# A change to a kernel

A Trainium2 kernel in raw Bass. Each change is traced through the code before it is run; then its result is given, and at the end why.

## The inputs

From the reference program:

~~~python
kernel_name = 'mk_decoder_preln_d4_seqx_r8_66ca7a'
~~~

The reference program's inputs, by name, type and shape:

~~~text
x: float32 [1, 1024, 128]
ctx_1024: float32 [1, 6404, 128]
mask_SxS_bc0: bool [1024, 1024]
mask_BxSxS2_if1: int32 [1, 1024, 6404]
mask_BxS2_bk0: bool [1, 6404]
mask_BxS2_if0: int32 [1, 6404]
L0_attn_Wq: float32 [128, 128]
L0_attn_Wk: float32 [32, 128]
L0_attn_Wv: float32 [32, 128]
L0_attn_Wp: float32 [128, 128]
L0_attn_q_gain: float32 [16]
L0_xattn_Wq: float32 [128, 128]
L0_xattn_Wk: float32 [128, 128]
L0_xattn_Wv: float32 [128, 128]
L0_xattn_hist_W: float32 [128, 256]
L0_xattn_hist_b: float32 [256]
L0_xattn_hist_ln_g: float32 [256]
L0_xattn_hist_ln_b: float32 [256]
L0_xattn_ctx_W1: float32 [256, 64]
L0_xattn_ctx_b1: float32 [64]
L0_xattn_ctx_W2: float32 [64, 1]
L0_xattn_ctx_b2: float32 [1]
L0_xattn_kg_W1: float32 [256, 128]
L0_xattn_kg_b1: float32 [128]
L0_xattn_kg_ln_g: float32 [128]
L0_xattn_kg_ln_b: float32 [128]
L0_xattn_kg_W2: float32 [128, 144]
L0_xattn_kg_b2: float32 [144]
L0_xattn_proj_W: float32 [128, 128]
L0_xattn_proj_b: float32 [128]
L0_ffn_Wg: float32 [128, 8]
L0_ffn_W1: float32 [8, 128, 256]
L0_ffn_W2: float32 [8, 256, 128]
L1_attn_time_decay: float32 [128]
L1_attn_time_first: float32 [128]
L1_attn_time_mix_k: float32 [1, 1, 128]
L1_attn_time_mix_v: float32 [1, 1, 128]
L1_attn_time_mix_r: float32 [1, 1, 128]
L1_attn_W_key: float32 [128, 128]
L1_attn_W_value: float32 [128, 128]
L1_attn_W_receptance: float32 [128, 128]
L1_attn_W_output: float32 [128, 128]
L1_xattn_Wq: float32 [128, 128]
L1_xattn_Wk: float32 [128, 128]
L1_xattn_Wv: float32 [128, 128]
L1_xattn_Wo: float32 [128, 128]
L1_xattn_bo: float32 [128]
L1_ffn_W1: float32 [128, 512]
L1_ffn_b1: float32 [512]
L1_ffn_W2: float32 [512, 128]
L1_ffn_b2: float32 [128]
L2_attn_w_qkv: float32 [384, 128]
L2_attn_w_out: float32 [128, 128]
L2_attn_b_out: float32 [128]
L2_attn_proj: float32 [8, 16, 128]
L2_xattn_q_w: float32 [128, 128]
L2_xattn_q_b: float32 [128]
L2_xattn_kv_w: float32 [128, 256]
L2_xattn_kv_b: float32 [256]
L2_xattn_proj_w: float32 [128, 128]
L2_xattn_proj_b: float32 [128]
L2_ffn_gate_w: bfloat16 [32, 128]
L2_ffn_bias: float32 [32]
L2_ffn_W1: bfloat16 [32, 128, 64]
L2_ffn_W3: bfloat16 [32, 128, 64]
L2_ffn_W2: bfloat16 [32, 64, 128]
L2_ffn_sw1: bfloat16 [64, 128]
L2_ffn_sw3: bfloat16 [64, 128]
L2_ffn_sw2: bfloat16 [128, 64]
L3_attn_Wq: float32 [4, 128, 128]
L3_attn_Wk: float32 [4, 128, 128]
L3_attn_Wv: float32 [4, 128, 128]
L3_attn_Wg: float32 [4, 128, 128]
L3_attn_Wo: float32 [4, 128, 128]
L3_attn_W1: float32 [4, 128, 256]
L3_attn_W2: float32 [4, 256, 128]
L3_attn_ln_scale: float32 [128]
L3_attn_ln_bias: float32 [128]
L3_attn_gn_scale: float32 [4, 128]
L3_attn_gn_bias: float32 [4, 128]
L3_xattn_Wk: float32 [128, 128]
L3_xattn_bk: float32 [128]
L3_xattn_Wv: float32 [128, 128]
L3_xattn_bv: float32 [128]
L3_xattn_Wq: float32 [128, 128]
L3_xattn_bq: float32 [128]
L3_xattn_Woff: float32 [80, 128]
L3_xattn_boff: float32 [80]
L3_xattn_Wo: float32 [128, 128]
L3_xattn_bo: float32 [128]
L3_ffn_W1: float32 [8, 128, 512]
L3_ffn_b1: float32 [8, 512]
L3_ffn_W2: float32 [8, 512, 128]
L3_ffn_b2: float32 [8, 128]
~~~

## The kernel

This version passes the check below. Parts that the changes do not touch are left out, as marked.

~~~python
from contextlib import ExitStack
import concourse.bass as bass
from concourse import mybir
P = 128
T = 1024
NT = T // P
D = 128
H = 16
HD = D // H
S = 6404
KT = (S + P - 1) // P
SP = KT * P
BANK = 512
NBANK = 8
# ... lines 15 to 28 left out
    def __init__(self, eng, sem, base=0):
        self.eng, self.sem, self.base, self.n = eng, sem, base, 0
# ... lines 31 to 44 left out
    def sb(self, name, shape, dt=F32):
        return self.ctx.enter_context(self.nc.sbuf_tensor(self.unique(name), shape, dt))
    def sem(self, name):
        sem = self.nc.alloc_semaphore(self.unique(name))
        Stage.used.append(sem)
        return sem
# ... lines 51 to 70 left out
    def sb(self, name, shape, dt=F32):
        return self.ctx.enter_context(self.nc.sbuf_tensor(name, shape, dt))
# ... lines 73 to 77 left out
def setup(k, need):
# ... lines 79 to 83 left out
    with Stage(nc) as s:
# ... lines 85 to 113 left out
        def _(dve):
# ... lines 115 to 127 left out
            for i, (src, dst, r) in enumerate(pieces):
                dve.wait_ge(turned, i + 1)
                nc.vector.tensor_copy(dst, k.ps[0:src.shape[1], i % NBANK, 0:r]).then_inc(kept, 1)
        @block.tensor
        def _(pe):
# ... lines 133 to 135 left out
            for i, (src, dst, r) in enumerate(pieces):
                if i >= NBANK:
                    pe.wait_ge(kept, i - NBANK + 1)
                nc.tensor.transpose(k.ps[0:src.shape[1], i % NBANK, 0:r], src, k.ident[0:r, 0:r]).then_inc(turned, 1)
def normalise(k, affine=None, eps=1e-5, src=None, loads=()):
    nc = k.nc
    x = src or k.x
    with Stage(nc) as s:
        stats = s.sb("stats", [P, NT, 6])
        both = s.sb("both", [P, NT, 2])
# ... lines 146 to 163 left out
        def _(dve):
            for t in range(NT):
                nc.vector.bn_stats(stats[:, t, :], x[:, t, :]).then_inc(order, 1)
            for t in range(NT):
                dve.wait_ge(order, t + 1)
                nc.vector.bn_aggr(both[:, t, :], stats[:, t, :]).then_inc(order, 1)
            dve.wait_ge(order, 2 * NT)
            nc.vector.tensor_scalar(var[:], both[:, :, 1], eps, None, ALU.add).then_inc(var_ready, 1)
# ... lines 172 to 174 left out
            for t in range(NT):
                last = nc.vector.tensor_scalar(k.h[:, t, :], x[:, t, :], both[:, t, 0:1], inv[:, t:t + 1], ALU.subtract, ALU.mult)
# ... lines 177 to 209 left out
def row(k, name, n, at=0):
    return k.dram[name][at:at + n].partition_broadcast(P)
def project(k, srcT, tiles, w, n, dst, bias=None, act=None):
# ... lines 213 to 215 left out
    with Stage(nc) as s:
        product = s.sem("product")
# ... lines 218 to 220 left out
        def _(pe):
            for g, ts in enumerate(groups):
                if g >= NBANK:
                    pe.wait_ge(kept, g - NBANK + 1)
                for j, t in enumerate(ts):
                    last = nc.tensor.matmul(k.ps[:, g % NBANK, j * n:(j + 1) * n], srcT[:, t * P:(t + 1) * P], w,
                                            start=True, stop=True)
                last.then_inc(product, 1)
        @block.vector
        def _(dve):
            for g, ts in enumerate(groups):
                dve.wait_ge(product, g + 1)
                src = k.ps[:, g % NBANK, 0:len(ts) * n].rearrange("p (t n) -> p t n", n=n)
# ... lines 234 to 255 left out
def project_add(k, srcT, w, bias=None):
    nc = k.nc
    with Stage(nc) as s:
        product = s.sem("product")
# ... lines 260 to 262 left out
        def _(pe):
            for b in range(2):
# ... lines 265 to 268 left out
                last.then_inc(product, 1)
        @block.vector
        def _(dve):
            o = InOrder(dve, order)
            for b in range(2):
                part = k.x[:, 4 * b:4 * b + 4, :]
                dve.wait_ge(product, b + 1)
# ... lines 276 to 278 left out
def experts(k, E, F, w1, w2, func, gate=None, b1=None, b2=None, beside=None):
    nc = k.nc
    FC = F // P
    with Stage(nc) as s:
# ... lines 283 to 318 left out
        def _(act):
            for n in range(E * FC):
                e, c = divmod(n, FC)
# ... lines 322 to 371 left out
class MaskRows:
# ... lines 373 to 391 left out
    def sum_quarters(self, act, first, last):
        wide = S // 4
        for n in range(first, last):
            t, j = divmod(n, 4)
# ... lines 396 to 505 left out
        rows = choice_ffn(k, s)
# ... lines 507 to 516 left out
def time_mix_average(k, mixed):
    nc, dr = k.nc, k.dram
    with Stage(nc) as s:
# ... lines 520 to 541 left out
        product = s.sem("product")
# ... lines 543 to 547 left out
        def _(pe):
            for i, n in enumerate(("key", "value", "receptance")):
# ... lines 550 to 553 left out
                last.then_inc(product, 1)
        @block.scalar
        def _(act):
# ... lines 557 to 563 left out
            act.wait_ge(product, 3)
            nc.scalar.activation(kvr[:, 2, :], k.ps[:, 4:6, :].rearrange("p a b -> p (a b)"), ACT.Sigmoid).then_inc(powers, 1)
        @block.vector
        def _(dve):
# ... lines 568 to 582 left out
            for i in range(2):
                dve.wait_ge(product, i + 1)
# ... lines 585 to 608 left out
def linear_attention(k):
    nc, dr = k.nc, k.dram
    HH, HW = 8, 16
    with Stage(nc) as s:
# ... lines 613 to 623 left out
        with Stage(nc) as g:
            product = g.sem("product")
# ... lines 626 to 628 left out
            def _(pe):
                for i in range(2 * HH):
                    last = nc.tensor.matmul(k.ps[:, i // 4, (i % 4) * P:(i % 4 + 1) * P], wrows[:, i, :],
                                            proj[:, i % HH, :], start=True, stop=True)
                    if i % 4 == 3:
                        last.then_inc(product, 1)
                nc.tensor.transpose(k.ps[:, 4, 0:P], vrows[:], k.ident[:]).then_inc(product, 1)
            @block.vector
            def _(dve):
                for b in range(4):
                    dve.wait_ge(product, b + 1)
                    nc.vector.tensor_copy(folded[:, 4 * b:4 * b + 4, :],
                                          k.ps[:, b, :].rearrange("p (i f) -> p i f", f=D)).then_inc(kept, 1)
                dve.wait_ge(product, 5)
# ... lines 643 to 647 left out
        with Stage(nc) as g:
# ... lines 649 to 664 left out
            def _(pe):
                def both(h):
# ... lines 667 to 687 left out
                both(0)
                for h in range(HH):
                    pe.wait_ge(feat_ready, h + 1)
                    if h + 1 < HH:
                        both(h + 1)
# ... lines 693 to 702 left out
            def _(dve):
# ... lines 704 to 706 left out
                both = k.ps[:, 0:4, :].rearrange("p a b -> p (a b)")
                acc = k.ps[:, 6, 0:NT * 32].rearrange("p (t n) -> p t n", n=32)
                def negative(h):
# ... lines 710 to 712 left out
                    nc.vector.tensor_scalar(low[:], both, 0.0, None, ALU.min).then_inc(low_ready, 1)
                def feature(h):
# ... lines 715 to 717 left out
                    nc.vector.scalar_tensor_tensor(out=feat[:, h % 2, :], in0=both, scalar=0.0, in1=low[:],
# ... lines 719 to 751 left out
class LastWeights:
    def __init__(self, k, s):
# ... lines 754 to 759 left out
        ctxz = room[:, 0:SP + P]
        table = s.sb("table", [P, 2, NT, 8])
# ... lines 762 to 783 left out
        loads = [(table[:], dr["c_rot16"]), (within[:], dr["c_within"].rearrange("p h n -> p (h n)")),
# ... lines 785 to 803 left out
        loads += [(bias[:, 0, :], row(k, n + "bk", D)), (bias[:, 1, :], row(k, n + "bv", D)),
                  (ctxz[:, 2:2 + S], k.turned_dram[:, 0:S]), (mask[:, full:full + 1], dr["c_one32"])]
        self.loads, self.ends = loads, ends
        self.bias, self.ctxz = bias, ctxz
        self.line = room[:].rearrange("p (a m c) -> p a m c", a=4, m=HN)
        self.small = (table, within, powers_in, blocks, grow, head_of, ln, gn, bq, bq_col, bo, boff, where, head_row, mask)
# ... lines 810 to 818 left out
def routed_ffn(k, ahead):
# ... lines 820 to 823 left out
    with Stage(nc) as s:
# ... lines 825 to 831 left out
            before = g.sb("before", [P, P])
# ... lines 833 to 910 left out
        with Stage(nc) as g:
# ... lines 912 to 918 left out
            product = g.sem("product")
# ... lines 920 to 927 left out
            def _(pe):
                def up_products(q):
# ... lines 930 to 936 left out
                    if q >= 1:
                        pe.wait_ge(product, q)
# ... lines 939 to 972 left out
            def _(dve):
                for q in range(PAIRS + 1):
# ... lines 975 to 980 left out
                    if q < PAIRS:
                        one.then_inc(product, 1)
                        dve.wait_ge(product, q + 1)
# ... lines 984 to 1002 left out
def context_turned(k, s):
# ... lines 1004 to 1007 left out
    with Stage(nc) as g:
        rows = g.sb("rows", [P, KT, D])
# ... lines 1010 to 1023 left out
        def _(pe):
            for i, ts in enumerate(groups):
# ... lines 1026 to 1030 left out
                if i >= NBANK:
                    pe.wait_ge(kept, i - NBANK + 1)
                for j, t in enumerate(ts):
                    last = nc.tensor.transpose(k.ps[:, i % NBANK, j * P:(j + 1) * P], rows[:, t, :], k.ident[:])
                last.then_inc(turned, 1)
        @block.vector
        def _(dve):
            nc.vector.memset(rows[:, full, :], 0.0).then_inc(zeroed, 1)
            for i, ts in enumerate(groups):
                dve.wait_ge(turned, i + 1)
                nc.vector.tensor_copy(ctxT[:, ts[0] * P:(ts[-1] + 1) * P], k.ps[:, i % NBANK, 0:len(ts) * P]).then_inc(kept, 1)
# ... lines 1042 to 1062 left out
def context_sides(k, ctxT, wk, wv, bk, bv, joins=0, outer=None):
    nc = k.nc
    groups = [range(a, min(a + 4, KT)) for a in range(0, KT, 4)]
    with Stage(nc) as s:
# ... lines 1067 to 1141 left out
        def _(dve):
            dve.wait_ge(ones_set, 2)
            for g, ts in enumerate(groups):
# ... lines 1145 to 1159 left out
                for a in range(2):
# ... lines 1161 to 1164 left out
                    else:
                        both = bv.rearrange("p (h a d) -> p h a d", a=2, d=HD)[:, :, a, :].unsqueeze(1).to_broadcast([P, len(ts), H // 2, HD])
                        nc.vector.tensor_tensor(dst, mine, both, ALU.add).then_inc(values_kept, 1)
# ... lines 1168 to 1209 left out
def soft_ends(k, masked):
    nc = k.nc
    with Stage(nc) as s:
# ... lines 1213 to 1218 left out
        stored = s.sem("stored")
        block = s.block()
        @block.sync
        def _(sp):
# ... lines 1223 to 1226 left out
            sp.dma_start(k.soft_dram, ends[:]).then_inc(stored, 16)
            sp.dma_start(k.apart_dram, apart[:]).then_inc(stored, 16)
            sp.wait_ge(stored, 32)
# ... lines 1230 to 1236 left out
def end_row(k, masked):
    nc, dr = k.nc, k.dram
    full, rest = S // P, S % P
    with Stage(nc) as s:
# ... lines 1241 to 1246 left out
        stored = s.sem("stored")
# ... lines 1248 to 1255 left out
        def _(sp):
# ... lines 1257 to 1262 left out
            sp.dma_start(k.ends_dram, ends16[:]).then_inc(stored, 16)
            sp.wait_ge(stored, 16)
# ... lines 1265 to 1269 left out
RING = 3
# ... lines 1271 to 1317 left out
def cross(k, q, out, mask8=None, maskT=None, there=((), ())):
# ... lines 1319 to 1325 left out
    for e in steps:
        if e[0] == "scores":
            banks = RING
        elif e[0] in ("piece", "queries", "shifted", "sums"):
            ring_at[e] = len(ring_at)
            bank_of[e] = min(range(banks), key=lambda j: (uses[j], j)) if banks > RING else ring_at[e] % RING
# ... lines 1332 to 1336 left out
    for e in bank_of:
        if bank_of[e] >= RING:
# ... lines 1339 to 1341 left out
    with Stage(nc) as s:
# ... lines 1343 to 1354 left out
        nothing = s.sb("nothing", [P, BANK], mybir.dt.uint8)
# ... lines 1356 to 1382 left out
        def ring(e):
            return k.ps[:, (5 + bank_of[e]) % NBANK, :]
# ... lines 1385 to 1486 left out
        def _(pe):
# ... lines 1488 to 1520 left out
            def banks_opened(u):
                for first in range(2):
                    mine = (2 * (u % 2) + first - 5) % NBANK
                    if u < 2 and mine in opened:
                        read_wait(pe, opened[mine])
            def masks(u):
                h, t = divmod(u, KT)
# ... lines 1528 to 1536 left out
            def score(u):
                h, t = divmod(u, KT)
# ... lines 1539 to 1719 left out
def mask_turned(k, mask8, maskT):
# ... lines 1721 to 1723 left out
    with Stage(nc) as s:
# ... lines 1725 to 1728 left out
        stored = s.sem("stored")
        block = s.block()
        def place(i):
            b, m, cs = groups[i]
            return ((later if b else maskT)[:, cs[0]:cs[-1] + 1, m * P:(m + 1) * P],
                    k.ps[:, i % NBANK, 0:len(cs) * P].rearrange("p (c n) -> p c n", n=P))
        @block.tensor
        def _(pe):
            for i, (b, m, cs) in enumerate(groups):
                if i >= NBANK:
                    pe.wait_ge(odd_kept if i % 2 else even_kept, i // 2 - NBANK // 2 + 1)
                for j, c in enumerate(cs):
                    last = nc.tensor.matmul(k.ps[:, i % NBANK, j * P:(j + 1) * P], mask8[:, 4 * b + m, c * P:(c + 1) * P], k.ident16[:],
# ... lines 1742 to 1756 left out
        def _(sp):
            for g, cs in enumerate(fours):
                sp.wait_ge(even_kept, 2 * (g + 1))
                sp.wait_ge(odd_kept, 2 * (g + 1))
                sp.dma_start(k.mask_dram[:, cs[0]:cs[-1] + 1, :].rearrange("p t n -> p (t n)"),
                             later[:, cs[0]:cs[-1] + 1, :].rearrange("p t n -> p (t n)")).then_inc(stored, 16)
            sp.wait_ge(stored, 16 * len(fours))
def cross_attention(k):
    nc, dr = k.nc, k.dram
    with Stage(nc) as s:
# ... lines 1767 to 1769 left out
        wkv = s.sb("wkv", [P, 2 * D])
# ... lines 1771 to 1773 left out
        normalise(k, loads=[(wq[:], dr["L2_xattn_q_w"]), (wkv[:], dr["L2_xattn_kv_w"]), (wo[:], dr["L2_xattn_proj_w"]),
# ... lines 1775 to 1782 left out
        with Stage(nc) as g:
            ctxT = g.sb("ctxT", [P, SP])
            there = context_sides(k, ctxT, wkv[:, 0:D], wkv[:, D:2 * D], key_bias[:], bias[:, 1, :], JOINS, outer)
# ... lines 1786 to 1824 left out
def causal_attend(k, q, keys, values, later, out):
# ... lines 1826 to 1837 left out
    with Stage(nc) as s:
# ... lines 1839 to 1905 left out
        def _(pe):
# ... lines 1907 to 1911 left out
            def piece(e):
                _, h, m, c = e
                p, b = divmod(h, 2)
# ... lines 1915 to 1932 left out
            def score(e):
                _, h, t, a = e
                p, b = divmod(h, 2)
# ... lines 1936 to 1955 left out
            def weigh(e):
                _, h, i = e
                p, b = divmod(h, 2)
# ... lines 1959 to 1984 left out
            for e in steps:
# ... lines 1986 to 1991 left out
                elif e[0] == "shifted":
                    p, b = divmod(e[1], 2)
# ... lines 1994 to 2005 left out
        def _(act):
# ... lines 2007 to 2012 left out
            for e in steps:
                if e[0] in ("keys", "queries", "shifted"):
# ... lines 2015 to 2020 left out
                    else:
                        p, b = divmod(e[1], 2)
# ... lines 2023 to 2040 left out
        def _(dve):
            o = InOrder(dve, dve_order)
            def place_shift(h):
                p, b = divmod(h, 2)
# ... lines 2045 to 2066 left out
            def finish(e):
                p, b = divmod(e[1], 2)
# ... lines 2069 to 2128 left out
def ternary_attention(k):
# ... lines 2130 to 2134 left out
    with Stage(nc) as s:
# ... lines 2136 to 2139 left out
        table = s.sb("table", [P, 2, NT, HD // 2])
# ... lines 2141 to 2146 left out
        with Stage(nc) as g:
            rows = g.sb("rows", [P, 4, D])
            total = g.sb("total", [P, 4])
            inv = g.sb("inv", [P, 4])
            normalise(k, loads=[(rows[0:r, i, :], dr["L0_attn_" + n]) for i, (n, r) in enumerate(names)] +
                      [(gain[:], row(k, "L0_attn_q_gain", H)), (table[:], dr["c_rot8"]), (later[:], dr["c_before"])])
# ... lines 2153 to 2193 left out
        with Stage(nc) as g:
# ... lines 2195 to 2201 left out
            product = g.sem("product")
# ... lines 2203 to 2206 left out
            def _(pe):
# ... lines 2208 to 2210 left out
                last.then_inc(product, 1)
# ... lines 2212 to 2216 left out
            def _(dve):
                o = InOrder(dve, order)
                dve.wait_ge(product, 1)
# ... lines 2220 to 2235 left out
                for src, heads, at, fac in ((q[:], H, 0, var[:, :, 0:H]), (kk, KVH, D, var[:, :, H:H + KVH])):
# ... lines 2237 to 2239 left out
                    cos, sin = (table[:, a].unsqueeze(2).to_broadcast([P, NT, heads, half]) for a in range(2))
# ... lines 2241 to 2254 left out
        with Stage(nc) as g:
            order = g.sem("order")
            product = g.sem("product")
            block = g.block()
            @block.tensor
            def _(pe):
# ... lines 2261 to 2263 left out
                last.then_inc(product, 1)
            @block.vector
            def _(dve):
                o = InOrder(dve, order)
                dve.wait_ge(product, 1)
# ... lines 2269 to 2272 left out
def context_kernels(k, kern, beside):
# ... lines 2274 to 2276 left out
    with Stage(nc) as s:
        hist_w = s.sb("hist_w", [P, C])
        rows = s.sb("rows", [P, 3, C])
# ... lines 2280 to 2298 left out
        with Stage(nc) as g:
# ... lines 2300 to 2306 left out
            product = g.sem("product")
# ... lines 2308 to 2319 left out
            def _(pe):
                pe.wait_ge(weights_ready, 1)
                for i, ts in enumerate(pairs):
                    if i >= NBANK:
                        pe.wait_ge(centred, i - NBANK + 1)
                    for j, t in enumerate(ts):
                        last = nc.tensor.matmul(k.ps[:, i % NBANK, j * C:(j + 1) * C], ctxT[:, t * P:(t + 1) * P], hist_w[:],
                                                start=True, stop=True)
                    last.then_inc(product, 1)
            @block.vector
            def _(dve):
# ... lines 2331 to 2336 left out
                for i, ts in enumerate(pairs):
                    dve.wait_ge(product, i + 1)
                    n = len(ts)
                    nc.vector.tensor_tensor(eh[:, ts[0]:ts[0] + n, :], k.ps[:, i % NBANK, 0:n * C].rearrange("p (t c) -> p t c", c=C),
# ... lines 2341 to 2544 left out
def convolved_attention(k):
    nc, dr = k.nc, k.dram
    n = "L0_xattn_"
    with Stage(nc) as s:
# ... lines 2549 to 2560 left out
        stored = [s.sem(f"stored{i}") for i in range(2)]
# ... lines 2562 to 2564 left out
        with Stage(nc) as g:
# ... lines 2566 to 2569 left out
            product = g.sem("product")
# ... lines 2571 to 2574 left out
            def _(pe):
                for i in range(2):
# ... lines 2577 to 2579 left out
                    last.then_inc(product, 1)
# ... lines 2581 to 2583 left out
                last.then_inc(product, 1)
            @block.vector
            def _(dve):
                o = InOrder(dve, order)
                for i, (src, parts) in enumerate(((qT, qparts), (kT, kparts))):
                    dve.wait_ge(product, i + 1)
# ... lines 2590 to 2607 left out
                dve.wait_ge(product, 3)
# ... lines 2609 to 2612 left out
            def _(sp):
                sp.wait_ge(split, 1)
                sp.dma_start(k.parts_dram[0].rearrange("j p t -> p j t"), qparts[:].rearrange("p j b r -> p j (b r)")).then_inc(stored[0], 16)
                sp.wait_ge(split, 2)
                sp.dma_start(k.parts_dram[1, :, :, 0:T].rearrange("j p t -> p j t"), kparts[:]).then_inc(stored[1], 16)
        def load_stacks(sp):
            for i, (stack, wide, use) in enumerate(((qstack, QW, (0, 1, 2, 0, 1, 0)), (kstack, T, (0, 0, 0, 1, 1, 2)))):
                sp.wait_ge(stored[i], 16)
# ... lines 2621 to 2628 left out
        with Stage(nc) as g:
# ... lines 2630 to 2638 left out
            def _(dve):
                dve.wait_ge(turned, 1)
                for i in range(WINDOWS):
                    rows = min(WINDOW, T - i * WINDOW)
                    full, rest = divmod(rows, ROWS_OUT)
# ... lines 2644 to 2649 left out
def planes(k, qstack, kstack, v, kern, shifts, out, loaded):
# ... lines 2651 to 2654 left out
    with Stage(nc) as s:
# ... lines 2656 to 2712 left out
        def score_at(pe, u, i):
            win, g = divmod(u, 4)
            pair, b = divmod(i, 2)
# ... lines 2716 to 2724 left out
        def _(pe):
            def mix(u, b, cs):
                win, g = divmod(u, 4)
# ... lines 2728 to 2862 left out
        def _(dve):
            o = InOrder(dve, order)
            def keep_some(u, i):
                win = u // 4
                pair, b = divmod(i, 2)
# ... lines 2868 to 2889 left out
            def finish(u):
                win, g = divmod(u, 4)
# ... lines 2892 to 2932 left out
        self.at = {}
    def add(self, *name):
        assert name not in self.at
        self.at[name] = len(self.at) + 1
    def __call__(self, *name):
        return self.at[name]
CHUNK = 4
# ... lines 2940 to 2942 left out
LAYERS, RH, RW, RF = 4, 8, 16, 256
# ... lines 2944 to 3012 left out
def last_layer(k, out, ahead):
    nc = k.nc
    with Stage(nc) as s:
        layers_and_samples(k, ahead)
        stored = s.sem("stored")
        block = s.block()
        @block.sync
        def _(sp):
            sp.dma_start(out[0].rearrange("(t p) d -> p t d", p=P), k.x[:]).then_inc(stored, 16)
            sp.wait_ge(stored, 16)
def layers_and_samples(k, ahead):
# ... lines 3024 to 3030 left out
    with Stage(nc) as s:
        table, within, powers_in, blocks, grow, head_of, ln, gn, bq, bq_col, bo, boff, where, head_row, mask = ahead.small
# ... lines 3033 to 3044 left out
        both = s.sb("both", [P, CHUNK, 2])
# ... lines 3046 to 3074 left out
        line = ahead.line
# ... lines 3076 to 3103 left out
        def _(pool):
            nc.gpsimd.memset(vpar[:], 0.0).then_inc(zeroed, 1)
            nc.gpsimd.memset(state[:], 0.0).then_inc(zeroed, 1)
            for t in range(NT):
# ... lines 3108 to 3111 left out
                for j in range(HN):
                    nc.gpsimd.indirect_dma_start(line[:, t % 4, j, :], None, lines_of,
                                                 bass.IndirectOffsetOnAxis(ap=index[:, t, j:j + 1], axis=0)).then_inc(gathered[t % 4], 16)
        @block.tensor
        def _(pe):
# ... lines 3117 to 3124 left out
            def all_heads(j):
                both = vpar[:, 2 * j * D:2 * (j + 1) * D + 2 * RW].rearrange("p (a n) -> p a n", a=2)[:, :, 0:D]
                return both.rearrange("p a (g n) -> p g a n", n=2 * RW)[:, :, :, 0:RW]
# ... lines 3128 to 3350 left out
        def _(dve):
            o = InOrder(dve, order)
            def centre(src, dst, stats, both, var, dev, inv, at, width):
                for j in range(width):
                    o.step(nc.vector.bn_stats(stats[:, j, :], src[j]))
                    o.step(nc.vector.bn_aggr(both[:, j, :], stats[:, j, :]))
                nc.vector.tensor_scalar(var[:, 0:width], both[:, 0:width, 1], 1e-5, None, ALU.add).then_inc(vector_done, 1)
                dve.wait_ge(scalar_done, at)
                o.step(nc.vector.reciprocal(inv[:, 0:width], dev[:, 0:width]))
                for j in range(width - 1):
                    o.step(nc.vector.tensor_scalar(dst[:, j, :], src[j], both[:, j, 0:1], inv[:, j:j + 1], ALU.subtract, ALU.mult))
                j = width - 1
                return nc.vector.tensor_scalar(dst[:, j, :], src[j], both[:, j, 0:1], inv[:, j:j + 1], ALU.subtract, ALU.mult)
# ... lines 3364 to 3370 left out
            def retention(c, i):
# ... lines 3372 to 3374 left out
                centre(mine, hb, stats, both, var, dev, inv, by_act("dev1", c, i), width).then_inc(vector_done, 1)
# ... lines 3376 to 3402 left out
                def product(j):
# ... lines 3404 to 3422 left out
                product(0)
                product(1)
# ... lines 3425 to 3427 left out
                if width > 2:
                    dve.wait_ge(tensor_done, by_pe("scores1", c, i))
                    for j in range(2, width):
                        product(j)
# ... lines 3432 to 3442 left out
                centre(mine, hb, stats, both, var, dev, inv, by_act("dev3", c, i), width).then_inc(vector_done, 1)
# ... lines 3444 to 3447 left out
            def chain(c):
# ... lines 3449 to 3452 left out
                o.step(centre(outer, X, stats, both, var, dev, inv, by_act("dev", c), width))
# ... lines 3454 to 3456 left out
                centre(outer, hb, stats, both, var, dev, inv, by_act("dev4", c), width).then_inc(vector_done, 1)
# ... lines 3458 to 3484 left out
            def post(t):
# ... lines 3486 to 3488 left out
                o.step(nc.vector.tensor_tensor(near[:], line[:, t % 4, :, 0:2 * HD], bc(frac[:, 0, t, :], wide), ALU.mult))
                nc.vector.tensor_tensor(far[:], line[:, t % 4, :, 2 * HD:LINE], bc(frac[:, 1, t, :], wide), ALU.mult).then_inc(vector_done, 1)
# ... lines 3491 to 3512 left out
                o.step(nc.vector.tensor_tensor(mine, mine, bo[:], ALU.add))
            def prepare(half):
                first, width = GROUPS[half]
                wide = width * P
                mine = [k.x[:, first + j, :] for j in range(width)]
                centre(mine, hb, stats, both, var, dev, inv, by_act("dev5", half), width).then_inc(vector_done, 1)
                dve.wait_ge(tensor_done, by_pe("hT5", half))
                nc.vector.tensor_copy(hTc[:, 0:wide], k.ps[:, 4, 0:wide]).then_inc(vector_done, 1)
                dve.wait_ge(vector_done, by_dve("h5", half))
                u, v, w, sign = (hash_small[:, j, 0:width] for j in range(4))
                o.step(nc.vector.tensor_tensor(u, hb[:, 0:width, 0], hb[:, 0:width, 1], ALU.add))
                o.step(nc.vector.tensor_scalar(sign, u, 0.0, None, ALU.is_ge))
                o.step(nc.vector.tensor_scalar(sign, sign, 2.0, -1.0, ALU.mult, ALU.add))
                o.step(nc.vector.tensor_tensor(u, u, sign, ALU.mult))
                floor(o, nc, v, u, w)
                o.step(nc.vector.tensor_tensor(u, v, sign, ALU.mult))
                o.step(nc.vector.tensor_scalar(sign, u, 1.0 / HASHED, None, ALU.mult))
                floor(o, nc, v, sign, w)
                o.step(nc.vector.scalar_tensor_tensor(out=u, in0=v, scalar=-float(HASHED), in1=u, op0=ALU.mult, op1=ALU.add))
                nc.vector.tensor_copy(bucket_wide[:, 0:width], bc(u, [P, width, P])).then_inc(vector_done, 1)
            def expert(half, e):
                first, width = GROUPS[half]
                wide = width * P
                if e == 0:
                    dve.wait_ge(tensor_done, by_pe("bucketT", half))
                    o.step(nc.vector.tensor_copy(bucketT[:, 0:wide], k.ps[:, 4, 0:wide]))
                    o.step(nc.vector.tensor_scalar(qv[:, 1, 0:wide], bucketT[:, 0:wide], float(HASHED - 1), None, ALU.is_equal))
                else:
                    gated(half, e - 1)
            def gated(half, e):
                first, width = GROUPS[half]
                wide = width * P
                o.step(nc.vector.tensor_scalar(qv[:, e % 2, 0:wide], bucketT[:, 0:wide], float(e), None, ALU.is_equal))
                o.step(nc.vector.tensor_tensor(yT[:, 0:wide], qv[:, 0, 0:wide], qv[:, 1, 0:wide], ALU.add))
                dve.wait_ge(tensor_done, by_pe("narrow", half, e))
                nc.vector.scalar_tensor_tensor(out=gated_out[:, 0:wide], in0=k.ps[:, 6 + e % 2, 0:wide], scalar=hb2[:, e:e + 1], in1=yT[:, 0:wide],
                                               op0=ALU.add, op1=ALU.mult).then_inc(vector_done, 1)
                dve.wait_ge(vector_done, by_dve("gated", half, e))
                if e == 0:
                    o.step(nc.vector.tensor_scalar(mixed[:, 0:wide], gated_out[:, 0:wide], 0.5, None, ALU.mult))
                else:
                    last = nc.vector.scalar_tensor_tensor(out=mixed[:, 0:wide], in0=gated_out[:, 0:wide], scalar=0.5, in1=mixed[:, 0:wide], op0=ALU.mult, op1=ALU.add)
                    if e < HASHED - 1:
                        o.step(last)
                    else:
                        last.then_inc(vector_done, 1)
            def finish(half):
                first, width = GROUPS[half]
                wide = width * P
                gated(half, HASHED - 1)
                ts = slice(first, first + width)
                dve.wait_ge(tensor_done, by_pe("accT", half))
                o.step(nc.vector.tensor_tensor(k.x[:, ts, :], k.x[:, ts, :], pair(k.ps[:, 4, 0:wide]), ALU.add))
            o.step(nc.vector.memset(idle[:], 0.0))
            o.step(nc.vector.memset(eps[:], 1e-5))
            o.step(nc.vector.tensor_scalar(free[:], mask[:], -1.0, 1.0, ALU.mult, ALU.add))
            nc.vector.tensor_reduce(few[:, 0:1], free[:], AX.X, ALU.add).then_inc(counted, 1)
            by_head_v = raw[:, :, 2, :].rearrange("p l (h d) -> p l h d", d=RW)
            o.step(nc.vector.tensor_reduce(mean_v[:].rearrange("p (l h) -> p l h", l=LAYERS), by_head_v, AX.X, ALU.add))
            o.step(nc.vector.tensor_scalar(mean_v[:], mean_v[:], 1.0 / RW, None, ALU.mult))
            o.step(nc.vector.tensor_tensor(by_head_v, by_head_v,
                                           bc(mean_v[:].rearrange("p (l h) -> p l h", l=LAYERS), [P, LAYERS, RH, RW]), ALU.subtract))
            by_two = turn_c[:].rearrange("p t (f two) -> p t f two", two=2)
            o.step(nc.vector.tensor_copy(by_two, bc(table[:, 0], [P, NT, RW // 2, 2])))
            o.step(nc.vector.tensor_scalar(turn_s[:, :, 0, :], table[:, 1], -1.0, None, ALU.mult))
            o.step(nc.vector.tensor_copy(turn_s[:, :, 1, :], table[:, 1]))
            o.step(nc.vector.tensor_reduce(parity[:], head_of[:].rearrange("p (g v) -> p v g", v=2), AX.X, ALU.add))
            dve.wait_ge(spread, 1)
            o.step(nc.vector.tensor_scalar(few[:, 1:2], k.ps[:, 5, 0:1], -1.0, None, ALU.add))
            o.step(nc.vector.reciprocal(few[:, 2:3], few[:, 1:2]))
            o.step(nc.vector.tensor_scalar(few[:, 3:4], few[:, 1:2], -1.0, None, ALU.mult))
            dve.wait_ge(zeroed, 2)
            for kind, m in steps:
                if kind == "chain":
                    chain(m)
                elif kind == "post":
                    post(m)
                elif kind == "prepare":
                    prepare(m)
                elif kind == "expert":
# ... lines 3593 to 3598 stand in the diff
    table = k.table_dram
    with Stage(nc) as g:
# ... lines 3601 to 3623 stand in the diff
                nc.vector.memset(ctxz[:, 0:2], 0.0).then_inc(edges_ready, 1)
                nc.vector.memset(ctxz[:, S + 2:SP + P], 0.0).then_inc(edges_ready, 1)
# ... lines 3626 to 3653 stand in the diff
    k = Core(nc, dram)
    Stage.names = {}
    with k.ctx:
        k.x = k.sb("x_sb", [P, NT, D])
        k.h = k.sb("h", [P, NT, D])
        k.hT = k.sb("hT", [P, T])
        k.ident = k.sb("ident", [P, P])
        k.ident16 = k.sb("ident16", [P, P], BF16)
        k.lower = k.sb("lower", [P, P], BF16)
        k.split = k.sb("split", [P, P], BF16)
        k.iota = k.sb("iota", [P, P])
        k.ones = k.sb("ones", [P, P])
        k.ps = k.ctx.enter_context(nc.psum_tensor("ps", [P, NBANK, BANK], F32))
        k.table_dram = nc.dram_tensor("table", (SP, H * 4 * HD), F32, kind="Internal").ap()
        k.parts_dram = nc.dram_tensor("parts", (2, 3, P, WINDOWS * 4 * ROWS_IN), BF16, kind="Internal").ap()
        k.keys_dram = nc.dram_tensor("keys_parts", (3, P, SP), BF16, kind="Internal").ap()
        k.values_dram = nc.dram_tensor("values_heads", (P, H, KT, 2 * (HD + 1)), F32, kind="Internal").ap()
        k.mask_dram = nc.dram_tensor("mask_later", (P, KT, BANK), BF16, kind="Internal").ap()
        k.soft_dram = nc.dram_tensor("soft_ends", (KT, P), BF16, kind="Internal").ap()
        k.apart_dram = nc.dram_tensor("apart_ends", (JOINS, BANK), BF16, kind="Internal").ap()
        k.keys_apart_dram = nc.dram_tensor("keys_apart", (2, P, JOINS * BANK), BF16, kind="Internal").ap()
        k.turned_dram = nc.dram_tensor("context_turned", (P, SP), F32, kind="Internal").ap()
        k.ends_dram = nc.dram_tensor("ends_row", (KT, P), BF16, kind="Internal").ap()
        setup(k, need)
        give_back(nc)
        for n in SUBLAYERS[:-4]:
            if n not in DO:
                continue
            DO[n](k)
            give_back(nc)
        with Stage(nc) as s:
            ahead = LastWeights(k, s)
            routed_ffn(k, ahead)
            give_back(nc)
            last_layer(k, out, ahead)
DO = {"L0_attn": ternary_attention, "L0_xattn": convolved_attention, "L2_xattn": cross_attention,
      "L0_ffn": chosen_mixed_masked, "L1_ffn": relu_ffn, "L2_attn": linear_attention}
def constants():
    import numpy as np
    f = np.float32
    c = {"c_ident": np.eye(P, dtype=f)}
    c["c_iota"] = np.tile(np.arange(P, dtype=f), (P, 1))
    i = np.arange(P)
    c["c_same32"] = (i[:, None] // 32 == i[None, :] // 32).astype(f)
    c["c_before"] = (i[:, None] < i[None, :]).astype(f)
    c["c_spread"] = (np.arange(32)[:, None, None] == 2 * np.arange(16)[None, :, None] + i[None, None, :] // 64).astype(f)
    pos = np.arange(T, dtype=f)
    def rotation(width):
        inv = (1.0 / f(10000.0) ** (np.arange(0, width, 2, dtype=f) / f(width))).astype(f)
        ang = pos[:, None] * inv[None, :]
        both = np.stack([np.cos(ang), np.sin(ang)]).astype(f)
        return np.ascontiguousarray(both.reshape(2, NT, P, width // 2).transpose(2, 0, 1, 3))
    c["c_rot16"] = rotation(16)
    c["c_rot8"] = rotation(HD)
    gammas = (1.0 - np.exp(np.linspace(np.log(1 / 32), np.log(1 / 64), 8)).astype(f)).astype(np.float64)
    diff = i[None, None, :] - i[:, None, None]
    c["c_within"] = np.where(diff >= 0, gammas[None, :, None] ** np.maximum(diff, 0), 0.0).astype(f)
    c["c_powers"] = np.stack([gammas[None, :] ** (i[:, None] + 1), gammas[None, :] ** (127 - i[:, None])], 1).astype(f)
    blocks = (i[:, None] // 16 == i[None, :] // 16).astype(f)
    c["c_blocks"] = np.concatenate([blocks, (gammas[i // 16] ** 128)[:, None].astype(f)], 1)
    c["c_grow"] = (gammas[i // 16][:, None] ** (i[None, :] + 1)).astype(f)
    c["c_head_of"] = (i[:, None] // 16 == np.arange(8)[None, :]).astype(f)
    c["c_ends"] = np.where(np.arange(KT)[None, :] * P + i[:, None] < S, 0.0, MINUS_INF).astype(f)
    c["c_end_rows"] = np.ascontiguousarray(c["c_ends"].T)
    a, r = i // 64, i % 32
    c["c_fold"] = ((r[:, None] < HD + 1) & (a[:, None] * (HD + 1) + r[:, None] == np.arange(2 * (HD + 1))[None, :])).astype(f)
    c["c_fold18"] = (i[:, None] % 32 == np.arange(2 * (HD + 1))[None, :]).astype(f)
    r32 = np.arange(ROWS_IN)
    c["c_shifts"] = np.where((i[:, None, None] % ROWS_IN == r32[None, None, :] + np.arange(3)[None, :, None]) &
                             (r32[None, None, :] < ROWS_OUT), TINY, 0.0).astype(f)
    c["c_one32"] = np.ones((P, 1), np.int32)
    where = (np.arange(NT)[None, :, None] * P + i[:, None, None] + np.tile(np.arange(-3, 2), H)[None, None, :]).astype(f)
    c["c_where"] = where
    c["c_head_row"] = np.tile(np.repeat(np.arange(H), 5).astype(f), (P, 1))
    return c
def kernel(**inputs):
    import numpy as np
    import concourse.bacc as bacc
    from concourse.bass_utils import run_bass_kernel_spmd
    nc = bacc.Bacc("TRN2", target_bir_lowering=False, num_devices=1)
# ... lines 3734 to 3741 left out
~~~

## The check

Each version is built for the chip and then run in the instruction-level simulator with its race detector on. The run must end, and the outputs must be finite and agree with the reference within bounds. A version can fail by a data race, a semaphore race, a deadlock, NaN or inf, wrong values, a read of memory that it has not written, or a refusal by the build. The simulator fills memory that was never written with NaN and refuses most reads of bytes that still belong to an earlier tile. The race detector takes semaphore waits and drains, with what follows from them, as order. Queue order serves between TensorE's matmuls and transposes, except in the row-tile case below; on another engine it does not order a compute instruction's write after an earlier compute instruction's read, whatever the distance. It also counts as data races, when nothing orders them, two engines on one PSUM bank and 32-partition quadrant, reads included; two matmuls from different row tiles of one tiling mode into one bank and quadrant; and two Pool instructions in which different Q7 cores both read or both write the same 16 partitions, the cores being counted from each operand's start partition. A wait on an engine's compute instruction covers its earlier compute instructions. Most reads of SBUF or PSUM bytes last written under another tensor's name are refused, padding included.

## Change 1, to the kernel above

~~~diff
--- before.py
+++ after.py
@@ -3593,6 +3593,10 @@
                     expert(*m)
                 else:
                     finish(m)
+GROUPS_OF, EACH, RING = 3, 17, 6
+def adds_of(m):
+    g, t = divmod(m, EACH + 1)
+    return 2 * EACH * g + min(2 * t + 1, 2 * EACH)
 def deformable_lines(k, ahead):
     nc, dr = k.nc, k.dram
     n = "L3_xattn_"
@@ -3601,23 +3605,23 @@
         bias, ctxz = ahead.bias, ahead.ctxz
         wkv = g.sb("wkv", [P, 2 * D])
         zero = g.sb("zero", [1, H * LINE])
-        lines = g.sb("lines", [P, 3, H, 2, 2, HD])
+        lines = g.sb("lines", [P, RING, H, 2, 2, HD])
         with Stage(nc) as f:
             edges_ready = f.sem("edges_ready")
             product = f.sem("product")
             line_ready = f.sem("line_ready")
-            stored = [f.sem(f"stored{i}") for i in range(3)]
+            stored = [f.sem(f"stored{i}") for i in range(RING)]
             block = f.block()
             @block.tensor
             def _(pe):
                 pe.wait_ge(edges_ready, 5)
-                for t in range(KT):
-                    if t >= 4:
-                        pe.wait_ge(line_ready, 2 * (t - 3))
-                    for nb in range(2):
-                        last = nc.tensor.matmul(k.ps[:, 2 * (t % 4) + nb, 0:2 * D], ctxz[:, t * P + nb:t * P + nb + P], wkv[:],
-                                                start=True, stop=True)
-                    last.then_inc(product, 1)
+                for m in range(GROUPS_OF * (EACH + 1)):
+                    g, t = divmod(m, EACH + 1)
+                    if m >= NBANK:
+                        pe.wait_ge(line_ready, adds_of(m - NBANK))
+                    at = g * EACH * P + t
+                    rows = ctxz[:, at:at + EACH * P].rearrange("p (m e) -> p m e", e=EACH)[:, :, 0]
+                    nc.tensor.matmul(k.ps[:, m % NBANK, 0:2 * D], rows, wkv[:], start=True, stop=True).then_inc(product, 1)
             @block.vector
             def _(dve):
                 both = bias[:].rearrange("p c (h d) -> p h c d", h=H)
@@ -3626,28 +3630,33 @@
                 nc.vector.memset(zero[:], 0.0).then_inc(edges_ready, 1)
                 nc.vector.tensor_copy(wkv[:, 0:D], k.wT[n + "Wk"][:]).then_inc(edges_ready, 1)
                 nc.vector.tensor_copy(wkv[:, D:2 * D], k.wT[n + "Wv"][:]).then_inc(edges_ready, 1)
-                for t in range(KT):
-                    dve.wait_ge(product, t + 1)
-                    if t >= 3:
-                        dve.wait_ge(stored[t % 3], 16 * (t // 3))
-                    for nb in range(2):
-                        src = k.ps[:, 2 * (t % 4) + nb, 0:2 * D].rearrange("p (c h d) -> p h c d", c=2, h=H)
-                        nc.vector.tensor_tensor(lines[:, t % 3, :, nb], src, both, ALU.add).then_inc(line_ready, 1)
+                for m in range(GROUPS_OF * (EACH + 1)):
+                    g, t = divmod(m, EACH + 1)
+                    dve.wait_ge(product, m + 1)
+                    src = k.ps[:, m % NBANK, 0:2 * D].rearrange("p (c h d) -> p h c d", c=2, h=H)
+                    line = g * EACH + t
+                    if t > 0:
+                        nc.vector.tensor_tensor(lines[:, (line - 1) % RING, :, 1], src, both, ALU.add).then_inc(line_ready, 1)
+                    if t < EACH:
+                        if line >= RING:
+                            dve.wait_ge(stored[line % RING], 16 * (line // RING))
+                        nc.vector.tensor_tensor(lines[:, line % RING, :, 0], src, both, ALU.add).then_inc(line_ready, 1)
             @block.sync
             def _(sp):
-                for t in range(KT):
-                    sp.wait_ge(line_ready, 2 * t + 2)
-                    sp.dma_start(table[t * P:(t + 1) * P, :],
-                                 lines[:, t % 3].rearrange("p h a c d -> p (h a c d)")).then_inc(stored[t % 3], 16)
-                for i in range(3):
-                    sp.wait_ge(stored[i], 16 * ((KT - i + 2) // 3))
+                for n in range(KT):
+                    g, t = divmod(n, EACH)
+                    sp.wait_ge(line_ready, 2 * n + 2)
+                    rows = table[g * EACH * P:(g + 1) * EACH * P, :].rearrange("(p e) c -> p e c", e=EACH)
+                    sp.dma_start(rows[:, t, :], lines[:, n % RING].rearrange("p h a c d -> p (h a c d)")).then_inc(stored[n % RING], 16)
+                for i in range(RING):
+                    sp.wait_ge(stored[i], 16 * ((KT - i + RING - 1) // RING))
                 half = zero[:, 0:H * LINE // 2].rearrange("p (h r) -> p h r", h=H)
                 sp.wait_ge(edges_ready, 5)
                 def part(r, a):
                     return table[r:r + 1, :].rearrange("p (h a r) -> p h a r", h=H, a=2)[:, :, a, :]
                 for dst, src in ((table[0:1, :], zero[:]), (table[S + 2:S + 3, :], zero[:]), (part(1, 0), half), (part(S + 1, 1), half)):
                     sp.dma_start(dst, src).then_inc(stored[0], 16)
-                sp.wait_ge(stored[0], 16 * ((KT + 2) // 3 + 4))
+                sp.wait_ge(stored[0], 16 * ((KT + RING - 1) // RING + 4))
 SUBLAYERS = ["L0_attn", "L0_xattn", "L0_ffn", "L1_attn", "L1_xattn", "L1_ffn",
              "L2_attn", "L2_xattn", "L2_ffn", "L3_attn", "L3_xattn", "L3_ffn"]
 def build(nc, dram, out, need=SUBLAYERS):
~~~

### Trace

1. The hunks in order.
- Hunk 1 adds the module-level line `GROUPS_OF, EACH, RING = 3, 17, 6` and the function `adds_of`.
- Hunk 2 grows `lines` from 3 to `RING` slots and `stored` to `RING` semaphores. The PE loop becomes 54 single matmuls over banks `m % NBANK`, with stationary columns at step 17.
- Hunk 3 rewrites the DVE adds, so that one product feeds two lines. It also rewrites the sync loop, which now stores rows at a pitch of 17, and its final counts.

2. Sizes. S = 6404 gives KT = (6404 + 127) // 128 = 51 and SP = 6528. GROUPS_OF * EACH = 51 = KT, and EACH * P = 2176, so 3 * 2176 = 6528 = SP. `ctxz = room[:, 0:SP + P]` is 6656 wide. The largest start is 2 * 2176 + 17 = 4369 and its slice ends at 6545, inside 6656. The rearrange splits 2176 into 128 by 17, and `[:, :, 0]` leaves [128, 128] at element step 17. Partitions still come from dim 0, so the operand is legal; the stride costs at most speed.

3. Are the columns written? Columns 2 to 6405 come from the load of `k.turned_dram`. Columns 0:2 and S + 2:SP + P are memset. `pe.wait_ge(edges_ready, 5)` covers two edge memsets, `zero` and two copies into `wkv`. How the load's completion reaches PE is among the omitted lines, and the diff leaves that unchanged.

4. Values. Table row r needs the product of column r in half 0 and of column r + 1 in half 1. Line n = 17g + t stores row 2176g + 17p + t on partition p. Product (g, t) holds columns 2176g + t + 17p, which is half 0 of line n. Product (g, t + 1) supplies half 1, written through `lines[:, (line - 1) % RING, :, 1]`. For t = 17, line - 1 = 17g + 16, the group's last line. The mapping is right.

5. Counts on `line_ready`. Product t = 0 gives 1 add, t = 1 to 16 give 2 each, and t = 17 gives 1: 34 per group. After product t the group total is min(2t + 1, 34), which is what `adds_of` returns. At m = 8 PE waits for adds_of(0) = 1, and bank 0 has then been read. At m = 26, m - 8 = 18 is (1, 0), so the wait is 35, its only add. At m = 53, m - 8 = 45 is (2, 9): 68 + 19 = 87. Each bank is read before it is rewritten, and `product` at m + 1 guards the opposite direction.

6. Can a line be stored too soon? Half 1 of line 17g + t is add 34g + 2t + 2 = 2n + 2, exactly the sync wait. Line 0 waits for 2, line 25 for 52 and line 50 for 102, the final total. Half 0 came earlier on the same engine.

7. Slot reuse. Line 6 waits for stored[0] >= 16; line 48 waits for stored[0] >= 128, after the eight stores of lines 0 to 42. The half 1 write goes into a slot whose half 0 write already waited. Each semaphore has one DMA in flight, as the Trainium skill's DMA page asks of shared completion counts. Line 6 needs store 0, which needs only 2 adds, so no cycle forms. The final counts are 9, 9, 9, 8, 8, 8, and stored[0] ends at 16 * 13 after the four edge stores. All agree.

8. Space. `lines` is 512 fp32 per slot, 2 KiB, so it grows by 6 KiB per partition. The total cannot be formed from the printed lines.

9. New names. GROUPS_OF, EACH and adds_of appear nowhere else in the printed lines, but RING does. The kernel has `RING = 3` at module level ahead of `cross`. Hunk 1 is unindented between `layers_and_samples` and `def deformable_lines`, so it too binds the module global. Does `cross` see 3 or 6? Python looks a global up when the function runs, and `build` calls the sublayers after the whole module has been loaded. So `cross` sees 6, unless an omitted line rebinds it; none is printed.

10. Is `cross` reached? `build` runs `SUBLAYERS[:-4]`, which includes L2_xattn, and DO maps that to `cross_attention`. The latter prepares `there = context_sides(...)`, matching the `there` argument of `cross`; the call itself is in omitted lines.

11. What 6 does there. At a "scores" step `banks = RING`, and afterwards `bank_of[e] = ... if banks > RING else ring_at[e] % RING`. `ring(e)` is `k.ps[:, (5 + bank_of[e]) % NBANK, :]`. With 3 the indices 0, 1, 2 map to banks 5, 6, 7. With 6 the indices 3, 4, 5 map to banks 0, 1, 2. `banks_opened` computes `mine = (2 * (u % 2) + first - 5) % NBANK`: scores of even u occupy banks 0 and 1, those of odd u banks 2 and 3. Ring events after the scores begin now land in banks that scores use.

12. Does some wait close this? `for e in bank_of: if bank_of[e] >= RING` precedes omitted lines, which evidently fill `opened`. Bank 0 is index 3, bank 1 index 4 and bank 2 index 5. With RING = 6 none passes the test, so `if u < 2 and mine in opened: read_wait(pe, opened[mine])` no longer waits for the readers of early events in banks 0 to 2. Even where it does wait, it applies only to u < 2, so later ring events in banks 0 to 2 have no such guard against the scores. The Trainium skill's PSUM page says that two engines on one bank and quadrant collide and that the hardware does not arbitrate.

13. Other outcomes. Ring matmuls in score banks can also overwrite live scores and give wrong values. A build assertion or a cycle would rest on omitted lines.

14. Weighing. The rewritten table code holds at every count. The rebound RING disturbs `cross`, which runs before the new code. Losing the `opened` waits and sharing banks 0 to 2 leaves a PE write unordered against another engine's read. A data race on PSUM is the forecast, with wrong values next.

Verdict before the run: it fails with a data race (chance of passing: 5 in 100).

### Result

The version failed with a data race.

~~~text
PsumBankConflict: PSUM bank conflict (core 0): PE WRITE(ps) and the earlier DVE READ(ps) both use PSUM bank 0, partitions 0-31, and nothing orders them: the earlier instruction is DVE instruction #2041 and engine PE is only synchronized with DVE instructions through #2034.
Prior Instruction I-32706 : DVE TENSOR_TENSOR_REDUCE_SUB_MAX wait:S[ring_free3_1]>=16 out=[dt.bfloat16@junk_1_set+1536:[[3584, 128], [1, 512]], dt.float32@maxima_2_set+108:[[208, 128], [1, 1]]] in=[dt.float32@ps_set:[[4096, 128], [1, 512]], dt.uint8@mask8_1_set+2048:[[52224, 128], [1, 512]], -300000000000000000000000000000000000000, 1] isa_opcode=174 verify=True op_name=TENSOR_TENSOR_REDUCE_SUB_MAX rd1_en=True subdim=0 shape=CustomDveShape.TTSS imm2=0.0 row=1 perf_max=0 stateful=False 
Current Instruction I-17784 :  PE Matmult out=[dt.float32@ps_set:[[4096, 128], [1, 512]]] in=[dt.bfloat16@maskT_1_set:[[26112, 64], [1, 512]], dt.bfloat16@split_set:[[128, 64], [1, 128]]] start_tensor_calc=True stop_tensor_calc=False tile_size=(64, 128) tile_position=(0, 0) 
~~~

## Trying a fix

Steps 9 to 12 found this fault. `TENSOR_TENSOR_REDUCE_SUB_MAX` on DVE is #2041, reading PSUM bank 0 from `ps`; the PE `Matmult` into that bank is synchronized only through #2034. The repair gives the table code its own name, so that `RING = 3` stands again for `cross`.

~~~diff
--- before.py
+++ after.py
@@ -3594,5 +3594,5 @@
                 else:
                     finish(m)
-GROUPS_OF, EACH, RING = 3, 17, 6
+GROUPS_OF, EACH, SLOTS = 3, 17, 6
 def adds_of(m):
     g, t = divmod(m, EACH + 1)
@@ -3606,10 +3606,10 @@
         wkv = g.sb("wkv", [P, 2 * D])
         zero = g.sb("zero", [1, H * LINE])
-        lines = g.sb("lines", [P, RING, H, 2, 2, HD])
+        lines = g.sb("lines", [P, SLOTS, H, 2, 2, HD])
         with Stage(nc) as f:
             edges_ready = f.sem("edges_ready")
             product = f.sem("product")
             line_ready = f.sem("line_ready")
-            stored = [f.sem(f"stored{i}") for i in range(RING)]
+            stored = [f.sem(f"stored{i}") for i in range(SLOTS)]
             block = f.block()
             @block.tensor
@@ -3637,9 +3637,9 @@
                     line = g * EACH + t
                     if t > 0:
-                        nc.vector.tensor_tensor(lines[:, (line - 1) % RING, :, 1], src, both, ALU.add).then_inc(line_ready, 1)
+                        nc.vector.tensor_tensor(lines[:, (line - 1) % SLOTS, :, 1], src, both, ALU.add).then_inc(line_ready, 1)
                     if t < EACH:
-                        if line >= RING:
-                            dve.wait_ge(stored[line % RING], 16 * (line // RING))
-                        nc.vector.tensor_tensor(lines[:, line % RING, :, 0], src, both, ALU.add).then_inc(line_ready, 1)
+                        if line >= SLOTS:
+                            dve.wait_ge(stored[line % SLOTS], 16 * (line // SLOTS))
+                        nc.vector.tensor_tensor(lines[:, line % SLOTS, :, 0], src, both, ALU.add).then_inc(line_ready, 1)
             @block.sync
             def _(sp):
@@ -3648,7 +3648,7 @@
                     sp.wait_ge(line_ready, 2 * n + 2)
                     rows = table[g * EACH * P:(g + 1) * EACH * P, :].rearrange("(p e) c -> p e c", e=EACH)
-                    sp.dma_start(rows[:, t, :], lines[:, n % RING].rearrange("p h a c d -> p (h a c d)")).then_inc(stored[n % RING], 16)
-                for i in range(RING):
-                    sp.wait_ge(stored[i], 16 * ((KT - i + RING - 1) // RING))
+                    sp.dma_start(rows[:, t, :], lines[:, n % SLOTS].rearrange("p h a c d -> p (h a c d)")).then_inc(stored[n % SLOTS], 16)
+                for i in range(SLOTS):
+                    sp.wait_ge(stored[i], 16 * ((KT - i + SLOTS - 1) // SLOTS))
                 half = zero[:, 0:H * LINE // 2].rearrange("p (h r) -> p h r", h=H)
                 sp.wait_ge(edges_ready, 5)
@@ -3657,5 +3657,5 @@
                 for dst, src in ((table[0:1, :], zero[:]), (table[S + 2:S + 3, :], zero[:]), (part(1, 0), half), (part(S + 1, 1), half)):
                     sp.dma_start(dst, src).then_inc(stored[0], 16)
-                sp.wait_ge(stored[0], 16 * ((KT + RING - 1) // RING + 4))
+                sp.wait_ge(stored[0], 16 * ((KT + SLOTS - 1) // SLOTS + 4))
 SUBLAYERS = ["L0_attn", "L0_xattn", "L0_ffn", "L1_attn", "L1_xattn", "L1_ffn",
              "L2_attn", "L2_xattn", "L2_ffn", "L3_attn", "L3_xattn", "L3_ffn"]
~~~

With the rename, `RING` keeps the value 3 for `cross`, whose bank choice and `opened` waits return to those of the passing version. The table code keeps six slots, its stride of 17 and its counts, which the trace checked at each edge. What remains open is the SBUF total with 6 KiB more for `lines`, and a fault in the new table code that the first race hid. The failing run was built with those six slots, so space is unlikely to fail. Chance of passing: 88 in 100.

The patched version passed the check.

The pass confirms that the rebound name set off the race, and that the new table code, which kept six slots, its stride of 17 and its counts, holds in the simulator. It does not show which ring event the reader was, and the patched version was not run on a chip. The patch cures the fault and gives up no part of the change. Renaming the `RING` that `cross` reads would also serve, but some of its uses may lie in left-out lines.

## Why change 1 failed

The deciding rule is that two engines may not use one PSUM bank and quadrant with nothing ordering them. It stands in the message and on the Trainium skill's PSUM page. Before the change, a ring confined to banks 5, 6 and 7 once the scores begin, and likely the `opened` waits for earlier events, protected these lines. A chip could be harmed: the hardware does not arbitrate, so a collision can spoil data (not run).

The trace in hindsight. Step 9 decided it by asking what `cross` sees; steps 11 and 12 carried 6 through to banks 0 to 2. One step is false: step 7's "Each semaphore has one DMA in flight" misses the four edge stores, which all increment `stored[0]` with no wait between them. It is harmless, since the last wait asks for the full 16 * 13.

Step 10 rested on the left-out call of `cross`, and step 12 guessed that left-out lines fill `opened`. Whether the reader was an early event that lost its `opened` wait or a later one placed by `% RING` stays open. The patched version's pass settles the space doubt of step 8 for this build, and shows that the simulator accepts the new table code of steps 2 to 7. Step 13's wrong values were not seen in a run; the patched version removes their cause too.

To carry over. When a change adds a module-level constant, search the whole file for that name: a function defined earlier reads the new value when it runs. Here a bank-ring size likely also decided which waits were built.
